# Spacing out the Pool engine's embedding gathers with small scratch memsets

A Trainium2 kernel in raw Bass, reviewed for correctness before it was run.

## The reference

~~~python
import numpy as np
import jax
import jax.numpy as jnp
def _softmax(x, axis=-1):
    return jax.nn.softmax(x, axis=axis)
def _gelu(x):
    return jax.nn.gelu(x, approximate=True)
def _silu(x):
    return jax.nn.silu(x)
def _sigmoid(x):
    return jax.nn.sigmoid(x)
def _layernorm(x, axis=-1, eps=1e-05):
    m = jnp.mean(x, axis=axis, keepdims=True)
    v = jnp.var(x, axis=axis, keepdims=True)
    return (x - m) / jnp.sqrt(v + eps)
def _scatter_add(tgt, idx, src, axis=0):
    return tgt.at[idx].add(src)
def _segment_sum(src, seg, n):
    return jax.ops.segment_sum(src, seg, n)
kernel_name = 'mk_dlrm_tower_d1_rec_r8_83852e'
def setup_inputs(seed: int=0):
    np.random.seed(seed)
    _w = jnp.asarray
    def _rec_inputs():
        import jax
        import jax.numpy as jnp
        _tk = jax.random.key(seed)
        dense_ctx = jax.random.normal(jax.random.fold_in(_tk, 190), (2048, 16), jnp.float32)
        ids = jnp.stack([jax.random.randint(jax.random.fold_in(_tk, 200 + f), (2048,), 0, v, jnp.int32) for f, v in enumerate([125000, 1000, 1250, 1000, 125000, 125000, 1250, 12500, 12500, 12500, 1000, 1250, 1000, 12500, 12500, 1250, 1000, 12500, 1250, 1000, 1000, 1000, 1250, 1000, 1000, 12500, 1250, 1000, 1000, 1000, 1000, 1000, 1000, 1000, 1250, 12500, 1000, 1000, 1000])], axis=1)
        tbl_0 = 0.05 * jax.random.normal(jax.random.fold_in(_tk, 500 + 0), (125000, 64), jnp.float32)
        tbl_1 = 0.05 * jax.random.normal(jax.random.fold_in(_tk, 500 + 1), (1000, 64), jnp.float32)
        tbl_2 = 0.05 * jax.random.normal(jax.random.fold_in(_tk, 500 + 2), (1250, 64), jnp.float32)
        tbl_3 = 0.05 * jax.random.normal(jax.random.fold_in(_tk, 500 + 3), (1000, 64), jnp.float32)
        tbl_4 = 0.05 * jax.random.normal(jax.random.fold_in(_tk, 500 + 4), (125000, 64), jnp.float32)
        tbl_5 = 0.05 * jax.random.normal(jax.random.fold_in(_tk, 500 + 5), (125000, 64), jnp.float32)
        tbl_6 = 0.05 * jax.random.normal(jax.random.fold_in(_tk, 500 + 6), (1250, 64), jnp.float32)
        tbl_7 = 0.05 * jax.random.normal(jax.random.fold_in(_tk, 500 + 7), (12500, 64), jnp.float32)
        tbl_8 = 0.05 * jax.random.normal(jax.random.fold_in(_tk, 500 + 8), (12500, 64), jnp.float32)
        tbl_9 = 0.05 * jax.random.normal(jax.random.fold_in(_tk, 500 + 9), (12500, 64), jnp.float32)
        tbl_10 = 0.05 * jax.random.normal(jax.random.fold_in(_tk, 500 + 10), (1000, 64), jnp.float32)
        tbl_11 = 0.05 * jax.random.normal(jax.random.fold_in(_tk, 500 + 11), (1250, 64), jnp.float32)
        tbl_12 = 0.05 * jax.random.normal(jax.random.fold_in(_tk, 500 + 12), (1000, 64), jnp.float32)
        tbl_13 = 0.05 * jax.random.normal(jax.random.fold_in(_tk, 500 + 13), (12500, 64), jnp.float32)
        tbl_14 = 0.05 * jax.random.normal(jax.random.fold_in(_tk, 500 + 14), (12500, 64), jnp.float32)
        tbl_15 = 0.05 * jax.random.normal(jax.random.fold_in(_tk, 500 + 15), (1250, 64), jnp.float32)
        tbl_16 = 0.05 * jax.random.normal(jax.random.fold_in(_tk, 500 + 16), (1000, 64), jnp.float32)
        tbl_17 = 0.05 * jax.random.normal(jax.random.fold_in(_tk, 500 + 17), (12500, 64), jnp.float32)
        tbl_18 = 0.05 * jax.random.normal(jax.random.fold_in(_tk, 500 + 18), (1250, 64), jnp.float32)
        tbl_19 = 0.05 * jax.random.normal(jax.random.fold_in(_tk, 500 + 19), (1000, 64), jnp.float32)
        tbl_20 = 0.05 * jax.random.normal(jax.random.fold_in(_tk, 500 + 20), (1000, 64), jnp.float32)
        tbl_21 = 0.05 * jax.random.normal(jax.random.fold_in(_tk, 500 + 21), (1000, 64), jnp.float32)
        tbl_22 = 0.05 * jax.random.normal(jax.random.fold_in(_tk, 500 + 22), (1250, 64), jnp.float32)
        tbl_23 = 0.05 * jax.random.normal(jax.random.fold_in(_tk, 500 + 23), (1000, 64), jnp.float32)
        tbl_24 = 0.05 * jax.random.normal(jax.random.fold_in(_tk, 500 + 24), (1000, 64), jnp.float32)
        tbl_25 = 0.05 * jax.random.normal(jax.random.fold_in(_tk, 500 + 25), (12500, 64), jnp.float32)
        tbl_26 = 0.05 * jax.random.normal(jax.random.fold_in(_tk, 500 + 26), (1250, 64), jnp.float32)
        tbl_27 = 0.05 * jax.random.normal(jax.random.fold_in(_tk, 500 + 27), (1000, 64), jnp.float32)
        tbl_28 = 0.05 * jax.random.normal(jax.random.fold_in(_tk, 500 + 28), (1000, 64), jnp.float32)
        tbl_29 = 0.05 * jax.random.normal(jax.random.fold_in(_tk, 500 + 29), (1000, 64), jnp.float32)
        tbl_30 = 0.05 * jax.random.normal(jax.random.fold_in(_tk, 500 + 30), (1000, 64), jnp.float32)
        tbl_31 = 0.05 * jax.random.normal(jax.random.fold_in(_tk, 500 + 31), (1000, 64), jnp.float32)
        tbl_32 = 0.05 * jax.random.normal(jax.random.fold_in(_tk, 500 + 32), (1000, 64), jnp.float32)
        tbl_33 = 0.05 * jax.random.normal(jax.random.fold_in(_tk, 500 + 33), (1000, 64), jnp.float32)
        tbl_34 = 0.05 * jax.random.normal(jax.random.fold_in(_tk, 500 + 34), (1250, 64), jnp.float32)
        tbl_35 = 0.05 * jax.random.normal(jax.random.fold_in(_tk, 500 + 35), (12500, 64), jnp.float32)
        tbl_36 = 0.05 * jax.random.normal(jax.random.fold_in(_tk, 500 + 36), (1000, 64), jnp.float32)
        tbl_37 = 0.05 * jax.random.normal(jax.random.fold_in(_tk, 500 + 37), (1000, 64), jnp.float32)
        tbl_38 = 0.05 * jax.random.normal(jax.random.fold_in(_tk, 500 + 38), (1000, 64), jnp.float32)
        _rk = jax.random.fold_in(_tk, 7)
        W_top1 = 0.0363456 * jax.random.normal(jax.random.fold_in(_tk, 801), (757, 512), jnp.float32)
        W_top2 = 0.0441942 * jax.random.normal(jax.random.fold_in(_tk, 802), (512, 256), jnp.float32)
        W_top3 = 0.0625 * jax.random.normal(jax.random.fold_in(_tk, 803), (256, 1), jnp.float32)
        b_top1 = jnp.zeros((512,), jnp.float32)
        b_top2 = jnp.zeros((256,), jnp.float32)
        return (dense_ctx, ids, tbl_0, tbl_1, tbl_2, tbl_3, tbl_4, tbl_5, tbl_6, tbl_7, tbl_8, tbl_9, tbl_10, tbl_11, tbl_12, tbl_13, tbl_14, tbl_15, tbl_16, tbl_17, tbl_18, tbl_19, tbl_20, tbl_21, tbl_22, tbl_23, tbl_24, tbl_25, tbl_26, tbl_27, tbl_28, tbl_29, tbl_30, tbl_31, tbl_32, tbl_33, tbl_34, tbl_35, tbl_36, tbl_37, tbl_38, W_top1, b_top1, W_top2, b_top2, W_top3)
    dense_ctx, ids, tbl_0, tbl_1, tbl_2, tbl_3, tbl_4, tbl_5, tbl_6, tbl_7, tbl_8, tbl_9, tbl_10, tbl_11, tbl_12, tbl_13, tbl_14, tbl_15, tbl_16, tbl_17, tbl_18, tbl_19, tbl_20, tbl_21, tbl_22, tbl_23, tbl_24, tbl_25, tbl_26, tbl_27, tbl_28, tbl_29, tbl_30, tbl_31, tbl_32, tbl_33, tbl_34, tbl_35, tbl_36, tbl_37, tbl_38, W_top1, b_top1, W_top2, b_top2, W_top3 = _rec_inputs()
    def _L0_rec_setup():
        import jax, jax.numpy as jnp
        import numpy as np
        NUM_FIELDS = 39
        _ROW, _COL = np.triu_indices(NUM_FIELDS, k=1)
        key = jax.random.key(seed)
        x = jax.random.normal(key, (2048, NUM_FIELDS, 64), dtype=jnp.float32)
        return {'x': x}
    _L0_rec_all = _L0_rec_setup()
    _L0_rec_in = {k: v for k, v in _L0_rec_all.items() if k in ()}
    del _L0_rec_all
    return {'dense_ctx': dense_ctx, 'ids': ids, 'tbl_0': tbl_0, 'tbl_1': tbl_1, 'tbl_2': tbl_2, 'tbl_3': tbl_3, 'tbl_4': tbl_4, 'tbl_5': tbl_5, 'tbl_6': tbl_6, 'tbl_7': tbl_7, 'tbl_8': tbl_8, 'tbl_9': tbl_9, 'tbl_10': tbl_10, 'tbl_11': tbl_11, 'tbl_12': tbl_12, 'tbl_13': tbl_13, 'tbl_14': tbl_14, 'tbl_15': tbl_15, 'tbl_16': tbl_16, 'tbl_17': tbl_17, 'tbl_18': tbl_18, 'tbl_19': tbl_19, 'tbl_20': tbl_20, 'tbl_21': tbl_21, 'tbl_22': tbl_22, 'tbl_23': tbl_23, 'tbl_24': tbl_24, 'tbl_25': tbl_25, 'tbl_26': tbl_26, 'tbl_27': tbl_27, 'tbl_28': tbl_28, 'tbl_29': tbl_29, 'tbl_30': tbl_30, 'tbl_31': tbl_31, 'tbl_32': tbl_32, 'tbl_33': tbl_33, 'tbl_34': tbl_34, 'tbl_35': tbl_35, 'tbl_36': tbl_36, 'tbl_37': tbl_37, 'tbl_38': tbl_38, 'W_top1': W_top1, 'b_top1': b_top1, 'W_top2': W_top2, 'b_top2': b_top2, 'W_top3': W_top3}
def reference(dense_ctx, ids, tbl_0, tbl_1, tbl_2, tbl_3, tbl_4, tbl_5, tbl_6, tbl_7, tbl_8, tbl_9, tbl_10, tbl_11, tbl_12, tbl_13, tbl_14, tbl_15, tbl_16, tbl_17, tbl_18, tbl_19, tbl_20, tbl_21, tbl_22, tbl_23, tbl_24, tbl_25, tbl_26, tbl_27, tbl_28, tbl_29, tbl_30, tbl_31, tbl_32, tbl_33, tbl_34, tbl_35, tbl_36, tbl_37, tbl_38, W_top1, b_top1, W_top2, b_top2, W_top3):
    import jax
    import jax.numpy as jnp
    def _L0_rec_ref(x):
        import jax, jax.numpy as jnp
        import numpy as np
        NUM_FIELDS = 39
        _ROW, _COL = np.triu_indices(NUM_FIELDS, k=1)
        s = jnp.sum(x, axis=-1)
        return s[:, _ROW] * s[:, _COL]
    e = jnp.stack([tbl_0[ids[:, 0]], tbl_1[ids[:, 1]], tbl_2[ids[:, 2]], tbl_3[ids[:, 3]], tbl_4[ids[:, 4]], tbl_5[ids[:, 5]], tbl_6[ids[:, 6]], tbl_7[ids[:, 7]], tbl_8[ids[:, 8]], tbl_9[ids[:, 9]], tbl_10[ids[:, 10]], tbl_11[ids[:, 11]], tbl_12[ids[:, 12]], tbl_13[ids[:, 13]], tbl_14[ids[:, 14]], tbl_15[ids[:, 15]], tbl_16[ids[:, 16]], tbl_17[ids[:, 17]], tbl_18[ids[:, 18]], tbl_19[ids[:, 19]], tbl_20[ids[:, 20]], tbl_21[ids[:, 21]], tbl_22[ids[:, 22]], tbl_23[ids[:, 23]], tbl_24[ids[:, 24]], tbl_25[ids[:, 25]], tbl_26[ids[:, 26]], tbl_27[ids[:, 27]], tbl_28[ids[:, 28]], tbl_29[ids[:, 29]], tbl_30[ids[:, 30]], tbl_31[ids[:, 31]], tbl_32[ids[:, 32]], tbl_33[ids[:, 33]], tbl_34[ids[:, 34]], tbl_35[ids[:, 35]], tbl_36[ids[:, 36]], tbl_37[ids[:, 37]], tbl_38[ids[:, 38]]], axis=1)
    z = _L0_rec_ref(e)
    z = z.reshape(z.shape[0], -1)
    h = jnp.concatenate([z, dense_ctx], axis=1)
    h = jnp.maximum(h @ W_top1 + b_top1, 0.0)
    h = jnp.maximum(h @ W_top2 + b_top2, 0.0)
    y = h @ W_top3
    return y
_drawn_inputs = setup_inputs
def setup_inputs(seed=0):
    import zlib
    import numpy as np
    out = dict(_drawn_inputs(seed))
    spreads = {'b_top1': (0.0, 0.1), 'b_top2': (0.0, 0.1)}
    factors = {}
    for name, (base, spread) in spreads.items():
        noise = np.random.default_rng([zlib.crc32(name.encode()), seed]).standard_normal(out[name].shape)
        drawn = base * np.exp(spread * noise) if base else spread * noise
        out[name] = jnp.asarray(drawn.astype(out[name].dtype))
    for name, factor in factors.items():
        out[name] = (out[name] * factor).astype(out[name].dtype)
    return out
~~~

## The kernel before

This version passed the check below.

Parts that the change does not touch are left out, as marked.

~~~python
from contextlib import ExitStack
import concourse.bass as bass
from concourse import mybir
ALU = mybir.AluOpType
ACT = mybir.ActivationFunctionType
AX = mybir.AxisListType
F32 = mybir.dt.float32
BF16 = mybir.dt.bfloat16
F32R = mybir.dt.float32r
I32 = mybir.dt.int32
P = 128
BATCH = 2048
CHUNK = 512
CHUNKS = BATCH // CHUNK
TILES = CHUNK // P
DIM = 64
FIELDS = 39
DENSE = 16
VOCAB = [125000, 1000, 1250, 1000, 125000, 125000, 1250, 12500, 12500, 12500, 1000, 1250, 1000, 12500, 12500,
         1250, 1000, 12500, 1250, 1000, 1000, 1000, 1250, 1000, 1000, 12500, 1250, 1000, 1000, 1000, 1000,
         1000, 1000, 1000, 1250, 12500, 1000, 1000, 1000]
SHELVES = 125
W8, W10, WMID = 8, 10, 100
F8 = [f for f in range(FIELDS) if VOCAB[f] == SHELVES * W8]
F10 = [f for f in range(FIELDS) if VOCAB[f] == SHELVES * W10]
EARLY = F8 + F10
MIDDLE = [f for f in range(FIELDS) if VOCAB[f] == SHELVES * WMID]
LARGE = [f for f in range(FIELDS) if VOCAB[f] > SHELVES * WMID]
NE, NA, NB = len(EARLY), len(MIDDLE), len(LARGE)
NL = NA + NB
ORDER = EARLY + MIDDLE + LARGE
SUMMED = (1, 4, 5, 5)
NMID = max(SUMMED)
ROW_SUMMED = (1, 3)
PAIR_SUMMED = tuple(m for m in range(NMID) if m not in ROW_SUMMED)
LANE = 32
PER_GROUP = P // LANE
GROUPS = NE // PER_GROUP
GROUP_W = [W8 if ORDER[g * PER_GROUP] in F8 else W10 for g in range(GROUPS)]
G8 = GROUP_W.count(W8)
BATCHES = [(0, 3), (3, G8), (G8, GROUPS)]
PARTS = 3
PAIR_ROWS = 16
PIECES = 4
STAGES = 4
STAGE_COLS = PAIR_ROWS * WMID
SLOT_COLS = WMID // PIECES
SLOT_HALVES = [(0, 13), (13, SLOT_COLS)]
LANE_PLAN = [[0, 1, 6], [2, 3, 6], [4, 5]]
ONE_ROW = 3 * LANE + PARTS * NA
RE = 3 * LANE
NQ = 2 * NB
NBCOL = NQ + DENSE + 1
RB = PARTS * NBCOL
KCH = 6
KROWS = [126, 126, 126, 126, 126, P]
SELECTS = ["FE", 0, 1, 2, "FL", 3, 4, "F5", 5]
SEL_ROWS = {"FE": 126, 0: 126, 1: 126, 2: 126, "FL": 126, 3: 126, 4: 126, "F5": P, 5: P}
SEL_DEPTH = {"FE": RE, 0: RE, 1: RE, 2: RE, "FL": P, 3: P, 4: RE, "F5": P, 5: RB}
H1, H2 = 512, 256
M1, M2 = H1 // P, H2 // P
ROUND = 12582912.0
C_PART, C_J8, C_J10, C_INV, C_OFF, C_NEGW, C_B2 = range(7)
O_W3 = C_B2 + M2
O_BAND = O_W3 + M2 * LANE
BAND = 2 * PAIR_ROWS + LANE - 2
NFC = O_BAND + BAND
O_ID = 0
O_LANES = O_ID + P
O_SUM = O_LANES + GROUPS * P
O_SEL = O_SUM + 8 * LANE
O_SLOT = O_SEL + len(SELECTS) * P
NBC = O_SLOT + WMID
HOTS = 8
ROW_RING = 2 * TILES
ZS, ZRING = 3, 4
SPREAD_FIELDS = {0: NE, 1: 4 * PER_GROUP}
SPREAD = [(c, f) for c in (0, 1) for f in list(range(SPREAD_FIELDS[c])) + list(range(NE, NE + SUMMED[c]))]
SLOT_SPREAD = 2
SLOTS_BY_DVE = (4, 5, 6)
def mid_row(c, i):
    return c * LANE + NE + i if i < 4 else NE + SUMMED[0] + sum(max(n - 4, 0) for n in SUMMED[:c]) + i - 4
def build_tower(nc, ids_rows, ids_cols, dense_rows, early_tabs, mid_tabs, gathered, w1, w2, fconst, bconst, out):
    with ExitStack() as ctx:
        def sb(name, shape, dt):
            return ctx.enter_context(nc.sbuf_tensor(name, shape, dt))
        def ps(name):
            return ctx.enter_context(nc.psum_tensor(name, [P, CHUNK], F32))
        def sem(name):
            return ctx.enter_context(nc.semaphore(name))
        shelf_dram = nc.dram_tensor("shelf_scratch", (CHUNKS, LANE, CHUNK), BF16, kind="Internal").ap()
        slot_dram = nc.dram_tensor("slot_scratch", (PER_GROUP, CHUNKS, LANE // PER_GROUP, CHUNK), BF16, kind="Internal").ap()
        fc = sb("fc", [P, NFC], F32)
        bc = sb("bc", [P, NBC], BF16)
        shelf_h = sb("shelf_h", [P, CHUNK], BF16)
        slot_h = sb("slot_h", [P, CHUNK], BF16)
        idc = sb("idc", [P, CHUNKS * TILES, NL], I32)
        mid_shelf = sb("mid_shelf", [P, CHUNKS * TILES, NMID], F32)
        mid_slot = sb("mid_slot", [P, CHUNKS * TILES, NMID], F32)
        stage = sb("stage", [P, STAGES, STAGE_COLS], F32)
        tparts = sb("tparts", [P, NE, LANE], BF16)
        trest = sb("trest", [P, 3 * PER_GROUP * W8], F32)
        mid_rest = sb("mid_rest", [P, WMID], F32)
        mid_sums = sb("mid_sums", [P, max(len(ROW_SUMMED), 1), WMID], F32)
        mparts = sb("mparts", [P, NMID, PARTS, WMID], BF16)
        mid_picked = sb("mid_picked", [P, 2, NMID, WMID], F32)
        hots = sb("hots", [P, HOTS, PER_GROUP, CHUNK], BF16)
        mid_hots = sb("mid_hots", [P, NMID, CHUNK], BF16)
        slot_b = sb("slot_b", [P, GROUPS, CHUNK], BF16)
        picked = sb("picked", [P, GROUPS, CHUNK], BF16)
        rows = sb("rows", [P, ROW_RING, NL, DIM], F32)
        asum = sb("asum", [P, TILES, NA], F32)
        arest = sb("arest", [P, TILES, NA], F32)
        aparts = sb("aparts", [P, TILES, P], BF16)
        bsum = sb("bsum", [P, TILES, NQ], F32)
        brest = sb("brest", [P, TILES, NQ], F32)
        bparts = sb("bparts", [P, CHUNKS * TILES, PARTS, NBCOL], BF16)
        dense = sb("dense", [P, CHUNKS * TILES, DENSE + 1], F32)
        s = sb("s", [P, 2, CHUNK], BF16)
        s_b = sb("s_b", [P, CHUNK], BF16)
        factors = sb("factors", [P, 3, CHUNK], F32)
        z = sb("z", [P, ZS, CHUNK], F32)
        z_hi = sb("z_hi", [P, ZRING, CHUNK], F32R)
        z_lo = sb("z_lo", [P, ZRING, CHUNK], F32R)
        w1_hi = sb("w1_hi", [P, KCH, H1], F32R)
        w1_lo = sb("w1_lo", [P, KCH, H1], F32R)
        w2_hi = sb("w2_hi", [P, M1, H2], F32R)
        w2_lo = sb("w2_lo", [P, M1, H2], F32R)
        h1_hi = sb("h1_hi", [P, M1, CHUNK], F32R)
        h1_lo = sb("h1_lo", [P, M1, CHUNK], F32R)
        h2 = sb("h2", [P, M2, CHUNK], F32)
        y_sb = sb("y_sb", [P, CHUNKS, P], F32)
        w1_early = rows[:, TILES:, :, :].rearrange("p t k d -> p (t k d)")[:, 0:(KCH - 1) * H1]
        w1_raw = [w1_early[:, k * H1:(k + 1) * H1] for k in range(KCH - 1)] + [y_sb[:, :, :].rearrange("p c n -> p (c n)")]
        w2_raw = h2[:, :, :].rearrange("p a (k n) -> p (a k) n", n=H2)
        idr = z[:, 0, :].bitcast(I32)
        shelf_f = z[:, 1, :]
        ident = bc[:, O_ID:O_ID + P]
        slots = bc[:, O_SLOT:NBC]
        ph = [ps(f"ph{m}") for m in range(M1)]
        G0, G1, S0, S1 = ps("g0"), ps("g1"), ps("s0"), ps("s1")
        SEL_BANKS = [S0, S1]
        ids_in = sem("ids_in")
        fc_in = sem("fc_in")
        bc1_in = sem("bc1_in")
        bc2_in = sem("bc2_in")
        bc3_in = sem("bc3_in")
        idc_in = sem("idc_in")
        dense_in = sem("dense_in")
        w1_in = sem("w1_in")
        w1_last_in = sem("w1_last_in")
        w2_in = sem("w2_in")
        stage_in = [sem(f"stage_in{i}") for i in range(STAGES)]
        hots_in = [sem(f"hots_in{i}") for i in range(HOTS)]
        mid_hots_in = sem("mid_hots_in")
        slots_in = [sem(f"slots_in{n}") for n in range(PER_GROUP)]
        shelf_out = sem("shelf_out")
        slot_out = sem("slot_out")
        rows_a_in = [sem(f"rows_a_in{t}") for t in range(ROW_RING)]
        rows_b_in = [sem(f"rows_b_in{t}") for t in range(ROW_RING)]
        y_out = sem("y_out")
        cleared = sem("cleared")
        ids_calc = sem("ids_calc")
        shelf_ready = sem("shelf_ready")
        slot_ready = sem("slot_ready")
        mid_ids_calc = sem("mid_ids_calc")
        dense_calc = sem("dense_calc")
        table_calc = sem("table_calc")
        mid_calc = sem("mid_calc")
        a_calc = sem("a_calc")
        b_calc = sem("b_calc")
        w1_rounded = sem("w1_rounded")
        w1_split = sem("w1_split")
        w2_rounded = sem("w2_rounded")
        w2_split = sem("w2_split")
        shelf_spread = sem("shelf_spread")
        shelf_copied = sem("shelf_copied")
        slot_spread = sem("slot_spread")
        slot_copied = sem("slot_copied")
        slot_copied_dve = sem("slot_copied_dve")
        table_summed = sem("table_summed")
        mid_summed = sem("mid_summed")
        rows_summed = sem("rows_summed")
        hot_ready = sem("hot_ready")
        mid_hot_ready = sem("mid_hot_ready")
        looked_up = sem("looked_up")
        picked_ready = sem("picked_ready")
        lanes_summed = sem("lanes_summed")
        early_ready = sem("early_ready")
        mid_looked_up = sem("mid_looked_up")
        mid_picked_ready = sem("mid_picked_ready")
        a_summed = sem("a_summed")
        b_summed = sem("b_summed")
        a_turned = sem("a_turned")
        b_turned = sem("b_turned")
        late_a_ready = sem("late_a_ready")
        late_b_ready = sem("late_b_ready")
        selected = sem("selected")
        factor_ready = sem("factor_ready")
        z_ready = sem("z_ready")
        z_high_ready = sem("z_high_ready")
        z_low_ready = sem("z_low_ready")
        l1_done = sem("l1_done")
        h1_done = sem("h1_done")
        h1_high_ready = sem("h1_high_ready")
        h1_low_ready = sem("h1_low_ready")
        l2_done = sem("l2_done")
        h2_ready = sem("h2_ready")
        y_done = sem("y_done")
        y_ready = sem("y_ready")
        def spread_count(c, f):
            return SPREAD.index((c, f)) + 1
        def slot_count(c, g):
            return c * GROUPS + g + 1 - sum(c > 0 or x < g for x in SLOTS_BY_DVE)
        def spread_group(c, g):
            return c < 2 and g * PER_GROUP < SPREAD_FIELDS[c]
        def hot_loads(c, g):
            u = c * GROUPS + g
            return sum(not spread_group(v // GROUPS, v % GROUPS) for v in range(u % HOTS, u + 1, HOTS))
        def mid_picks(c, t, a):
            return sum(SUMMED[:c]) * TILES + t * SUMMED[c] + a
        def mid_loads(c):
            return 16 * sum(1 + (SUMMED[x] > 4) for x in range(2, c + 1))
        def rows_a(c):
            return 16 * sum(NA - SUMMED[x] for x in range(c % 2, c + 1, 2))
        def rows_b(c):
            return 16 * NB * (c // 2 + 1)
        def selects(c, which):
            return c * len(SELECTS) + SELECTS.index(which) + 1
        block = ctx.enter_context(nc.Block())
        @block.sync
        def _(sp):
            def load_ids():
                sp.dma_start(idr, ids_rows).then_inc(ids_in, 16)
            def load_dense():
                sp.dma_start(dense[:, :, :], dense_rows).then_inc(dense_in, 16)
            def load_select():
                sp.dma_start(bc[:, O_SUM:], bconst[:, O_SUM:]).then_inc(bc3_in, 16)
            def load_lanes():
                sp.dma_start(bc[:, O_LANES:O_SUM], bconst[:, O_LANES:O_SUM]).then_inc(bc2_in, 16)
            def load_table(b, q):
                n, w = b * PIECES + q, early_tabs[b].shape[1] // (STAGES * PAIR_ROWS - 1)
                if n >= STAGES:
                    sp.wait_ge(table_summed, n - STAGES + 1)
                a, e = q * PAIR_ROWS * w, min((q + 1) * PAIR_ROWS * w, early_tabs[b].shape[1])
                sp.dma_start(stage[:, q, 0:e - a], early_tabs[b][:, a:e]).then_inc(stage_in[q], 16)
            def load_middle(m, q):
                if m == 0:
                    sp.wait_ge(table_summed, (len(BATCHES) - 1) * PIECES + q + 1)
                elif m - 1 in ROW_SUMMED:
                    sp.wait_ge(rows_summed, 2 * (ROW_SUMMED.index(m - 1) * PIECES + q + 1))
                else:
                    sp.wait_ge(mid_summed, PAIR_SUMMED.index(m - 1) * PIECES + q + 1)
                a, e = q * STAGE_COLS, min((q + 1) * STAGE_COLS, mid_tabs[m].shape[1])
                sp.dma_start(stage[:, q, 0:e - a], mid_tabs[m][:, a:e]).then_inc(stage_in[q], 16)
            def load_weights():
                sp.dma_start(w1_early, w1[:, 0:(KCH - 1) * H1]).then_inc(w1_in, 16)
                sp.dma_start(w1_raw[KCH - 1], w1[:, (KCH - 1) * H1:]).then_inc(w1_last_in, 16)
            def load_weights2():
                sp.dma_start(w2_raw, w2).then_inc(w2_in, 16)
            def store_ids():
                sp.wait_ge(slot_ready, 1)
                sp.dma_start(shelf_dram.rearrange("c f n -> (c f) n"), shelf_h[:, :]).then_inc(shelf_out, 16)
                for lane in range(PER_GROUP):
                    sp.dma_start(slot_dram[lane].rearrange("c g n -> (c g) n"), slot_h[lane:P:PER_GROUP, :]
                                 ).then_inc(slot_out, 16)
            def load_shelves(c, g):
                u = c * GROUPS + g
                sp.wait_ge(looked_up, u - HOTS + 1)
                sp.wait_ge(shelf_out, 16)
                sp.dma_start(hots[:, u % HOTS, :, :],
                             shelf_dram[c:c + 1, g * PER_GROUP:(g + 1) * PER_GROUP, :]
                             .rearrange("c f n -> c (f n)").partition_broadcast(P)).then_inc(hots_in[u % HOTS], 16)
            def load_mid_shelves(c):
                if SUMMED[c - 1]:
                    sp.wait_ge(mid_looked_up, (4, 8, 12, 16)[c - 1])
                sp.wait_ge(shelf_out, 16)
                n = min(SUMMED[c], 4)
                sp.dma_start(mid_hots[:, 0:n, :],
                             shelf_dram[c:c + 1, NE:NE + n, :]
                             .rearrange("c f n -> c (f n)").partition_broadcast(P)).then_inc(mid_hots_in, 16)
                if SUMMED[c] > 4:
                    a = mid_row(c, 4)
                    sp.dma_start(mid_hots[:, 4:SUMMED[c], :],
                                 shelf_dram[0:1, a:a + SUMMED[c] - 4, :]
                                 .rearrange("c f n -> c (f n)").partition_broadcast(P)).then_inc(mid_hots_in, 16)
            def load_slots(c):
                sp.wait_ge(picked_ready, c * GROUPS)
                sp.wait_ge(slot_out, 16 * PER_GROUP)
                for lane in range(PER_GROUP):
                    sp.dma_start(slot_b[lane * LANE:(lane + 1) * LANE, :, :],
                                 slot_dram[lane, c:c + 1, 0:GROUPS, :].partition_broadcast(LANE)).then_inc(slots_in[lane], 16)
            def store_y(c):
                sp.wait_ge(y_ready, c + 1)
                sp.dma_start(out[c * TILES:(c + 1) * TILES, :], y_sb[0:P:LANE, c, :]).then_inc(y_out, 16)
            load_ids()
            load_table(0, 0)
            load_table(0, 1)
            load_table(0, 2)
            load_table(0, 3)
            load_lanes()
            load_table(1, 0)
            load_table(1, 1)
            load_table(1, 2)
            load_table(1, 3)
            load_table(2, 0)
            load_table(2, 1)
            load_table(2, 2)
            load_table(2, 3)
            load_select()
            load_weights()
            load_weights2()
            store_ids()
            load_dense()
            load_middle(0, 0)
            load_middle(0, 1)
            load_middle(0, 2)
            load_middle(0, 3)
            load_middle(1, 0)
            load_middle(1, 1)
            load_middle(1, 2)
            load_middle(1, 3)
            load_middle(2, 0)
            load_middle(2, 1)
            load_middle(2, 2)
            load_middle(2, 3)
            load_shelves(1, 4)
            load_shelves(1, 5)
            load_shelves(1, 6)
            load_middle(3, 0)
            load_middle(3, 1)
            load_middle(3, 2)
            load_middle(3, 3)
            load_middle(4, 0)
            load_middle(4, 1)
            load_middle(4, 2)
            load_middle(4, 3)
            load_shelves(2, 0)
            load_shelves(2, 1)
            load_shelves(2, 2)
            load_shelves(2, 3)
            load_shelves(2, 4)
            load_shelves(2, 5)
            load_shelves(2, 6)
            load_slots(2)
            load_mid_shelves(2)
            load_shelves(3, 0)
            load_shelves(3, 1)
            load_shelves(3, 2)
            load_shelves(3, 3)
            load_mid_shelves(3)
            load_slots(3)
            load_shelves(3, 4)
            load_shelves(3, 5)
            load_shelves(3, 6)
            store_y(0)
            store_y(1)
            store_y(2)
            store_y(3)
            sp.wait_ge(y_out, 16 * CHUNKS)
        @block.gpsimd
        def _(pool):
            def fetch_a(c, t):
                n = c * TILES + t
                if c == 1 and t == 0:
                    pool.wait_ge(w1_split, KCH - 1)
                if c >= 2:
                    pool.wait_ge(a_summed, n - ROW_RING + 1)
                for i in range(SUMMED[c], NA):
                    pool.indirect_dma_start(rows[:, n % ROW_RING, i, :], None, gathered[i],
                                            bass.IndirectOffsetOnAxis(ap=idc[:, n, i:i + 1], axis=0)
                                            ).then_inc(rows_a_in[n % ROW_RING], 16)
            def fetch_b(c, t):
                n = c * TILES + t
                if c >= 2:
                    pool.wait_ge(b_summed, n - ROW_RING + 1)
                for i in range(NA, NL):
                    pool.indirect_dma_start(rows[:, n % ROW_RING, i, :], None, gathered[i],
                                            bass.IndirectOffsetOnAxis(ap=idc[:, n, i:i + 1], axis=0)
                                            ).then_inc(rows_b_in[n % ROW_RING], 16)
            pool.memset(tparts[:, :, :], 0.0)
            pool.memset(aparts[:, :, 0:ONE_ROW], 0.0)
            pool.memset(aparts[:, :, ONE_ROW:], 1.0)
            pool.memset(bparts[:, :, :, :], 0.0).then_inc(cleared, 1)
            pool.wait_ge(idc_in, 16)
            for c in range(CHUNKS):
                for t in range(TILES):
                    fetch_a(c, t)
                for t in range(TILES):
                    fetch_b(c, t)
        @block.vector
        def _(dve):
            def ids():
                dve.wait_ge(ids_in, 16)
                dve.wait_ge(fc_in, 16)
                dve.tensor_scalar(shelf_f, idr, fc[:, C_INV:C_INV + 1], fc[:, C_OFF:C_OFF + 1], ALU.mult,
                                  ALU.add).then_inc(ids_calc, 1)
                dve.wait_ge(ids_calc, 1)
                dve.tensor_scalar(shelf_h[:, :], shelf_f, ROUND, ROUND, ALU.add, ALU.subtract).then_inc(shelf_ready, 1)
                dve.wait_ge(shelf_ready, 1)
                dve.scalar_tensor_tensor(out=slot_h[:, :], in0=shelf_h[:, :], scalar=fc[:, C_NEGW:C_NEGW + 1],
                                         in1=idr, op0=ALU.mult, op1=ALU.add).then_inc(slot_ready, 1)
            def mid_ids():
                dve.wait_ge(idc_in, 16)
                dve.tensor_scalar(mid_shelf[:, :, :], idc[:, :, 0:NMID], 1.0 / WMID, 0.5 / WMID - 0.5, ALU.mult,
                                  ALU.add).then_inc(mid_ids_calc, 1)
                dve.wait_ge(mid_ids_calc, 1)
                dve.tensor_scalar(mid_shelf[:, :, :], mid_shelf[:, :, :], ROUND, ROUND, ALU.add,
                                  ALU.subtract).then_inc(mid_ids_calc, 1)
                dve.wait_ge(mid_ids_calc, 2)
                dve.scalar_tensor_tensor(out=mid_slot[:, :, :], in0=mid_shelf[:, :, :], scalar=-float(WMID),
                                         in1=idc[:, :, 0:NMID], op0=ALU.mult, op1=ALU.add).then_inc(mid_ids_calc, 1)
            def split(value, rest, part, calc, base):
                dve.tensor_copy(part(0), value).then_inc(calc, 1)
                dve.wait_ge(calc, base + 1)
                dve.tensor_tensor(rest, value, part(0), ALU.subtract).then_inc(calc, 1)
                dve.wait_ge(calc, base + 2)
                dve.tensor_copy(part(1), rest).then_inc(calc, 1)
                dve.wait_ge(calc, base + 3)
                dve.tensor_tensor(part(2), rest, part(1), ALU.subtract).then_inc(calc, 1)
            def split_dense():
                dve.wait_ge(dense_in, 16)
                dve.wait_ge(cleared, 1)
                split(dense[:, :, :], dense[:, :, :], lambda i: bparts[:, :, i, NQ:], dense_calc, 0)
            def split_tables(b):
                g, e = BATCHES[b]
                fa, fb, w = g * PER_GROUP, e * PER_GROUP, GROUP_W[g]
                n = (fb - fa) * w
                dve.wait_ge(cleared, 1)
                dve.wait_ge(table_summed, (b + 1) * PIECES)
                split(ph[b][0:SHELVES, 0:n].rearrange("p (f w) -> p f w", w=w),
                      trest[0:SHELVES, 0:n].rearrange("p (f w) -> p f w", w=w),
                      lambda i: tparts[0:SHELVES, fa:fb, i * w:(i + 1) * w], table_calc, 4 * b)
            def row_sum(m, q, x):
                n = ROW_SUMMED.index(m)
                a, e = SLOT_HALVES[x]
                dve.wait_ge(stage_in[q], 16 * (len(BATCHES) + m + 1))
                dve.tensor_reduce(mid_sums[0:SHELVES, n, q * SLOT_COLS + a:q * SLOT_COLS + e],
                                  stage[0:SHELVES, q, a * DIM:e * DIM].rearrange("p (w d) -> p w d", d=DIM), AX.X,
                                  ALU.add).then_inc(rows_summed, 1)
            def split_rows(m):
                n = ROW_SUMMED.index(m)
                dve.wait_ge(rows_summed, 2 * (n + 1) * PIECES)
                split(mid_sums[0:SHELVES, n, :], mid_rest[0:SHELVES, :],
                      lambda i: mparts[0:SHELVES, m, i, :], mid_calc, 4 * m)
            def split_mid(m, bank):
                dve.wait_ge(mid_summed, (PAIR_SUMMED.index(m) + 1) * PIECES)
                split(bank[0:SHELVES, 0:WMID], mid_rest[0:SHELVES, :],
                      lambda i: mparts[0:SHELVES, m, i, :], mid_calc, 4 * m)
            def split_w1(k):
                dve.wait_ge(w1_rounded, k + 1)
                dve.tensor_tensor(w1_lo[:, k, :], w1_raw[k], w1_hi[:, k, :].bitcast(F32),
                                  ALU.subtract).then_inc(w1_split, 1)
            def split_w2():
                dve.wait_ge(w2_rounded, 1)
                dve.tensor_tensor(w2_lo[:, :, :], w2_raw, w2_hi[:, :, :].bitcast(F32),
                                  ALU.subtract).then_inc(w2_split, 1)
            def hot(c, g):
                u = c * GROUPS + g
                if spread_group(c, g):
                    dve.wait_ge(shelf_copied, spread_count(c, (g + 1) * PER_GROUP - 1))
                else:
                    dve.wait_ge(hots_in[u % HOTS], 16 * hot_loads(c, g))
                dve.tensor_scalar(hots[0:SHELVES, u % HOTS, :, :], hots[0:SHELVES, u % HOTS, :, :],
                                  fc[0:SHELVES, C_PART:C_PART + 1], None, ALU.is_equal).then_inc(hot_ready, 1)
            def mid_hot(c):
                if c < 2:
                    dve.wait_ge(shelf_copied, spread_count(c, NE + SUMMED[c] - 1))
                else:
                    dve.wait_ge(mid_hots_in, mid_loads(c))
                dve.tensor_scalar(mid_hots[0:SHELVES, 0:SUMMED[c], :], mid_hots[0:SHELVES, 0:SUMMED[c], :],
                                  fc[0:SHELVES, C_PART:C_PART + 1], None, ALU.is_equal).then_inc(mid_hot_ready, 1)
            def slot_copy(c, g, bank):
                dve.wait_ge(slot_spread, c * GROUPS + g + 1)
                dve.tensor_copy(slot_b[:, g, :], bank[:, :]).then_inc(slot_copied_dve, 1)
            def pick(c, g, bank):
                if c == 0 and g in SLOTS_BY_DVE:
                    dve.wait_ge(slot_copied_dve, SLOTS_BY_DVE.index(g) + 1)
                elif c < SLOT_SPREAD:
                    dve.wait_ge(slot_copied, slot_count(c, g))
                elif g == 0:
                    for lane in range(PER_GROUP):
                        dve.wait_ge(slots_in[lane], 16 * (c - SLOT_SPREAD + 1))
                if c and g == 0:
                    dve.wait_ge(lanes_summed, c)
                dve.wait_ge(looked_up, c * GROUPS + g + 1)
                j = C_J8 if GROUP_W[g] == W8 else C_J10
                dve.scalar_tensor_tensor(out=picked[:, g, :], in0=slot_b[:, g, :], scalar=fc[:, j:j + 1],
                                         in1=bank[:, :], op0=ALU.is_equal, op1=ALU.mult).then_inc(picked_ready, 1)
            def mid_pick(c, t, a, b, bank, n):
                dve.wait_ge(mid_ids_calc, 3)
                dve.wait_ge(bc3_in, 16)
                if c and t == 0 and a == 0:
                    dve.wait_ge(a_calc, 4 * c)
                dve.wait_ge(mid_looked_up, n)
                for i in range(a, b):
                    dve.scalar_tensor_tensor(out=mid_picked[:, n % 2, i, :], in0=slots,
                                             scalar=mid_slot[:, c * TILES + t, i:i + 1],
                                             in1=bank[:, (i - a) * WMID:(i - a + 1) * WMID], op0=ALU.is_equal,
                                             op1=ALU.mult, accum_out=asum[:, t, i:i + 1]
                                             ).then_inc(mid_picked_ready, 1)
            def sum_a(c, t):
                slot, n = (c * TILES + t) % ROW_RING, SUMMED[c]
                dve.wait_ge(rows_a_in[slot], rows_a(c))
                dve.tensor_reduce(asum[:, t, n:NA], rows[:, slot, n:NA, :], AX.X, ALU.add).then_inc(a_summed, 1)
            def sum_b(c, t):
                slot = (c * TILES + t) % ROW_RING
                dve.wait_ge(rows_b_in[slot], rows_b(c))
                dve.tensor_reduce(bsum[:, t, 0:NB], rows[:, slot, NA:, :], AX.X, ALU.add).then_inc(b_summed, 1)
            def split_a(c):
                dve.wait_ge(cleared, 1)
                dve.wait_ge(a_summed, (c + 1) * TILES)
                if SUMMED[c]:
                    dve.wait_ge(mid_picked_ready, mid_picks(c, TILES, 0))
                if c:
                    dve.wait_ge(a_turned, c)
                split(asum[:, :, :], arest[:, :, :], lambda i: aparts[:, :, RE + i * NA:RE + (i + 1) * NA], a_calc, 4 * c)
            def split_b(c):
                dve.wait_ge(b_summed, (c + 1) * TILES)
                dve.tensor_tensor(bsum[:, :, NB:NB + 2], bsum[:, :, 0:1].to_broadcast([P, TILES, 2]), bsum[:, :, 1:3],
                                  ALU.mult).then_inc(b_calc, 1)
                dve.tensor_tensor(bsum[:, :, NB + 2:NQ], bsum[:, :, 1:2], bsum[:, :, 2:3], ALU.mult
                                  ).then_inc(b_calc, 1)
                dve.wait_ge(b_calc, 6 * c + 2)
                tiles = slice(c * TILES, (c + 1) * TILES)
                split(bsum[:, :, :], brest[:, :, :], lambda i: bparts[:, tiles, i, 0:NQ], b_calc, 6 * c + 2)
            def multiply(c, k):
                n = c * KCH + k
                f = 0 if k < 3 else 1 if k < 5 else 2
                at = selects(c, k)
                if n >= ZS:
                    dve.wait_ge(z_low_ready, n - ZS + 1)
                dve.wait_ge(factor_ready, c * 3 + f + 1)
                dve.wait_ge(selected, at)
                dve.tensor_tensor(z[0:KROWS[k], n % ZS, :], factors[0:KROWS[k], f, :],
                                  SEL_BANKS[(at - 1) % 2][0:KROWS[k], :], ALU.mult).then_inc(z_ready, 1)
            def z_low(c, k):
                n = c * KCH + k
                dve.wait_ge(z_high_ready, n + 1)
                dve.tensor_tensor(z_lo[0:KROWS[k], n % ZRING, :], z[0:KROWS[k], n % ZS, :],
                                  z_hi[0:KROWS[k], n % ZRING, :].bitcast(F32), ALU.subtract).then_inc(z_low_ready, 1)
            def h1_low(c, m):
                dve.wait_ge(h1_high_ready, c * M1 + m + 1)
                dve.scalar_tensor_tensor(out=h1_lo[:, m, :], in0=ph[m][:, :], scalar=0.0,
                                         in1=h1_hi[:, m, :].bitcast(F32), op0=ALU.max, op1=ALU.subtract
                                         ).then_inc(h1_low_ready, 1)
            mid_ids()
            ids()
            hot(0, 0)
            split_tables(0)
            pick(0, 0, G1)
            sum_a(0, 0)
            hot(0, 1)
            split_tables(1)
            slot_copy(0, 4, G1)
            hot(0, 2)
            pick(0, 1, G0)
            slot_copy(0, 5, G1)
            hot(0, 3)
            pick(0, 2, G0)
            hot(0, 4)
            pick(0, 3, G1)
            sum_a(0, 1)
            split_tables(2)
            hot(0, 5)
            pick(0, 4, G1)
            slot_copy(0, 6, G0)
            pick(0, 5, G1)
            hot(0, 6)
            split_w1(0)
            split_w1(1)
            split_w1(2)
            pick(0, 6, G0)
            split_w1(3)
            split_w2()
            sum_a(0, 2)
            split_w1(4)
            mid_hot(0)
            split_w1(5)
            split_dense()
            multiply(0, 0)
# ... lines 582 to 1689 left out
def kernel(**inputs):
# ... lines 1691 to 1695 left out
    def dram(name, a):
        a = np.ascontiguousarray(a)
        arrays[name] = a
        return nc.dram_tensor(name, a.shape, mybir.dt.from_np(a.dtype), kind="ExternalInput").ap()
# ... lines 1700 to 1731 left out
    out = nc.dram_tensor("out", (CHUNKS * TILES, P), F32, kind="ExternalOutput").ap()
# ... lines 1733 to 1738 left out
~~~

## The change

The Pool queue issues 116 indirect gathers for the middle and large embedding tables, and issuing them back to back floods the DMA engines that also serve the SP loads. The change adds a small BF16 scratch tile, `idle`, and clears it on Pool after every gather. Each clear takes Pool a short fixed time, so the gathers leave at a steadier pace and the other loads get their turn. No data path, semaphore count or result is meant to change.

~~~diff
--- before.py
+++ after.py
@@ -72,8 +72,9 @@
 O_SLOT = O_SEL + len(SELECTS) * P
 NBC = O_SLOT + WMID
 HOTS = 8
 ROW_RING = 2 * TILES
+PAUSE = 224
 ZS, ZRING = 3, 4
 SPREAD_FIELDS = {0: NE, 1: 4 * PER_GROUP}
 SPREAD = [(c, f) for c in (0, 1) for f in list(range(SPREAD_FIELDS[c])) + list(range(NE, NE + SUMMED[c]))]
 SLOT_SPREAD = 2
@@ -91,8 +92,9 @@
         shelf_dram = nc.dram_tensor("shelf_scratch", (CHUNKS, LANE, CHUNK), BF16, kind="Internal").ap()
         slot_dram = nc.dram_tensor("slot_scratch", (PER_GROUP, CHUNKS, LANE // PER_GROUP, CHUNK), BF16, kind="Internal").ap()
         fc = sb("fc", [P, NFC], F32)
         bc = sb("bc", [P, NBC], BF16)
+        idle = sb("idle", [P, PAUSE], BF16)
         shelf_h = sb("shelf_h", [P, CHUNK], BF16)
         slot_h = sb("slot_h", [P, CHUNK], BF16)
         idc = sb("idc", [P, CHUNKS * TILES, NL], I32)
         mid_shelf = sb("mid_shelf", [P, CHUNKS * TILES, NMID], F32)
@@ -369,16 +371,18 @@
                 for i in range(SUMMED[c], NA):
                     pool.indirect_dma_start(rows[:, n % ROW_RING, i, :], None, gathered[i],
                                             bass.IndirectOffsetOnAxis(ap=idc[:, n, i:i + 1], axis=0)
                                             ).then_inc(rows_a_in[n % ROW_RING], 16)
+                    pool.memset(idle[:, :], 0.0)
             def fetch_b(c, t):
                 n = c * TILES + t
                 if c >= 2:
                     pool.wait_ge(b_summed, n - ROW_RING + 1)
                 for i in range(NA, NL):
                     pool.indirect_dma_start(rows[:, n % ROW_RING, i, :], None, gathered[i],
                                             bass.IndirectOffsetOnAxis(ap=idc[:, n, i:i + 1], axis=0)
                                             ).then_inc(rows_b_in[n % ROW_RING], 16)
+                    pool.memset(idle[:, :], 0.0)
             pool.memset(tparts[:, :, :], 0.0)
             pool.memset(aparts[:, :, 0:ONE_ROW], 0.0)
             pool.memset(aparts[:, :, ONE_ROW:], 1.0)
             pool.memset(bparts[:, :, :, :], 0.0).then_inc(cleared, 1)
~~~

## The check

The check is the build for the chip, then a run in the instruction-level simulator with its race detector on. The run must end, and the outputs must be finite and agree with the reference within bounds. The ways it can end:

A. it passes
B. a data race: two accesses to the same memory (SBUF, PSUM or DRAM) that nothing orders, a PSUM bank conflict among them
C. a semaphore race: a wait that different increments can meet, or an increment or clear that is not ordered with a wait and can change what the wait sees
D. deadlock or hang: instructions wait on each other for ever, whether the build finds the cycle, the simulator stops, or the run times out
E. NaN or inf turns up in an output or on the way
F. wrong values: finite, but they differ from the reference by more than the check allows
G. a read of memory that was never written or still holds another tile's data, or an access out of bounds
H. the build refuses the kernel: no space, an operand or instruction that the hardware rules do not allow, or a check of the builder such as low-precision accumulation
I. the chip stops the program with an error

## The review, before the run

The doubtful point is the new buffer itself. `idle` is `[P, PAUSE]` BF16. Its only writer is `pool.memset(idle[:, :], 0.0)`, and nothing reads it. RAW and WAR hazards therefore cannot arise, and an uninitialised read is impossible. What remains is write after write.

Gathers per chunk are `4*(NA - SUMMED[c]) + 4*NB`, with NA = 8, NB = 3 and SUMMED = (1, 4, 5, 5). That gives 40 + 28 + 24 + 24 = 116. So 116 memsets write the same 448 bytes per partition, with no `.then_inc` and no wait on their own completion.

All 116 come from one engine in program order and write the same constant to the same partitions. The Trainium skill's GPSIMD page says each core takes its own 16 partitions of every instruction and starts the next after finishing its share. Its warning concerns reading partitions that a different core wrote. Here core k overwrites only what core k wrote, and an indirect DMA issue stands between any two memsets. On the machine these writes are ordered.

A detector that demands a semaphore for every same-engine overlap would still object. The old code offers no unsynchronised same-engine overwrite as a precedent. Where DVE reuses `z`, it waits on its own `z_low_ready`. The dump buffer `mid_picked` alternates over `n % 2`. The first two `aparts` memsets are disjoint. This place deserves the least trust.

Completion order on Pool is already relied upon. `cleared` is incremented only by the fourth initial memset, yet it covers `tparts` and `aparts` too. The new memsets come after it and do not change that.

**Space.** Adding up the `sb(...)` tensors gives about 211,528 bytes per partition. The largest are `hots` 32,768, `stage` 25,600, `rows` 22,528, and `w1_hi` and `w1_lo` at 12,288 each. Rounding each tensor to 32 bytes adds 56, and `idle` adds 448, for about 212,032. The Trainium skill's SBUF page leaves roughly 208 KiB, or 212,992 bytes, after descriptor scratch. It fits with under 1 KiB to spare.

**Semaphores.** The gathers keep their increments:
- `rows_a_in[n % ROW_RING]` receives 16 for each of `NA - SUMMED[c]` gathers, which matches `rows_a(c)`.
- `rows_b_in` receives 48 per visit, which matches `rows_b(c)`.
- The new memsets increment nothing, so no wait can be met by the wrong event.

**Ring reuse.**
- `fetch_a` still waits `a_summed >= n - ROW_RING + 1` from chunk 2, and `fetch_b` does the same with `b_summed`.
- The weight image aliased onto `rows[:, TILES:]` is still protected by `pool.wait_ge(w1_split, KCH - 1)` before the first gather of chunk 1.
- Each memset stands after its DMA and touches neither `rows` nor `idc`, so descriptor inputs and destinations are untouched.

**Deadlock.** The memsets wait on nothing. Pool's waits keep their order, so the wait graph is the old one. Slower gathers delay `sum_a` and `sum_b`, but no semaphore depends on elapsed time. About 116 short memsets add tens of microseconds to Pool at most.

**Port contention.** Pool and DVE share an SBUF port pair, so a memset may stall behind a DVE two-port instruction, or the reverse. That costs time and changes no value.

**Operand rules.** A BF16 SBUF memset of 0.0 on Pool already appears for `tparts` and `bparts`. `PAUSE = 224` is even and the tile is dense over 128 partitions. PSUM is not involved.

**Numerics.** No arithmetic operand changes, so the outputs stay as in the version that passed.

Only two suspicions remain: the repeated unsynchronised overwrite of `idle`, and the thin SBUF margin. In-order execution on identical partitions closes the first for the hardware, though not with certainty for a strict checker. The sum above closes the second.

A 0.53, B 0.39, C 0.01, D 0.01, E 0.005, F 0.01, G 0.005, H 0.035, I 0.005

Forecast: A.

## The result

The version failed with a data race.

~~~text
RaceCondition: Single-core race (core 0)
WRITE(idle) without proper synchronization with prior op WRITE(idle) which is Pool instruction #10, but this WRITE is only synchronized with Pool instructions through #4.
Prior Instruction I-215 :  PL Memset out=[dt.bfloat16@idle_set:[[224, 128], [1, 224]]] mode=Const constant=0 
Current Instruction I-219 :  PL Memset out=[dt.bfloat16@idle_set:[[224, 128], [1, 224]]] mode=Const constant=0 
~~~

## The repair

A later version passed the same check. Against the failing version:

~~~diff
--- before.py
+++ after.py
@@ -177,18 +177,19 @@
         w2_split = sem("w2_split")
         shelf_spread = sem("shelf_spread")
         shelf_copied = sem("shelf_copied")
         slot_spread = sem("slot_spread")
         slot_copied = sem("slot_copied")
         slot_copied_dve = sem("slot_copied_dve")
         table_summed = sem("table_summed")
         mid_summed = sem("mid_summed")
         rows_summed = sem("rows_summed")
+        paused = sem("paused")
         hot_ready = sem("hot_ready")
         mid_hot_ready = sem("mid_hot_ready")
         looked_up = sem("looked_up")
         picked_ready = sem("picked_ready")
         lanes_summed = sem("lanes_summed")
         early_ready = sem("early_ready")
         mid_looked_up = sem("mid_looked_up")
         mid_picked_ready = sem("mid_picked_ready")
         a_summed = sem("a_summed")
@@ -356,38 +357,47 @@
             load_shelves(3, 5)
             load_shelves(3, 6)
             store_y(0)
             store_y(1)
             store_y(2)
             store_y(3)
             sp.wait_ge(y_out, 16 * CHUNKS)
         @block.gpsimd
         def _(pool):
+            def pause(c, t, i):
+                number = sum(TILES * (NL - SUMMED[x]) for x in range(c))
+                if i < NA:
+                    number += t * (NA - SUMMED[c]) + i - SUMMED[c]
+                else:
+                    number += TILES * (NA - SUMMED[c]) + t * NB + i - NA
+                if number:
+                    pool.wait_ge(paused, number)
+                pool.memset(idle[:, :], 0.0).then_inc(paused, 1)
             def fetch_a(c, t):
                 n = c * TILES + t
                 if c == 1 and t == 0:
                     pool.wait_ge(w1_split, KCH - 1)
                 if c >= 2:
                     pool.wait_ge(a_summed, n - ROW_RING + 1)
                 for i in range(SUMMED[c], NA):
                     pool.indirect_dma_start(rows[:, n % ROW_RING, i, :], None, gathered[i],
                                             bass.IndirectOffsetOnAxis(ap=idc[:, n, i:i + 1], axis=0)
                                             ).then_inc(rows_a_in[n % ROW_RING], 16)
-                    pool.memset(idle[:, :], 0.0)
+                    pause(c, t, i)
             def fetch_b(c, t):
                 n = c * TILES + t
                 if c >= 2:
                     pool.wait_ge(b_summed, n - ROW_RING + 1)
                 for i in range(NA, NL):
                     pool.indirect_dma_start(rows[:, n % ROW_RING, i, :], None, gathered[i],
                                             bass.IndirectOffsetOnAxis(ap=idc[:, n, i:i + 1], axis=0)
                                             ).then_inc(rows_b_in[n % ROW_RING], 16)
-                    pool.memset(idle[:, :], 0.0)
+                    pause(c, t, i)
             pool.memset(tparts[:, :, :], 0.0)
             pool.memset(aparts[:, :, 0:ONE_ROW], 0.0)
             pool.memset(aparts[:, :, ONE_ROW:], 1.0)
             pool.memset(bparts[:, :, :, :], 0.0).then_inc(cleared, 1)
             pool.wait_ge(idc_in, 16)
             for c in range(CHUNKS):
                 for t in range(TILES):
                     fetch_a(c, t)
                 for t in range(TILES):
~~~

## Which parts matter

Each of these was run through the same check:

- only the part of the repair at lines 186 to 186 (from `hot_ready = sem("hot_ready")`) of the failing version: failed with a data race, as before
- the repair without its part at lines 375 to 375 (from `pool.memset(idle[:, :], 0.0)`) of the failing version: failed with a data race, as before
- the repair without its part at lines 384 to 384 (from `pool.memset(idle[:, :], 0.0)`) of the failing version: failed with a data race, as before

## Why

The fault is the line `pool.memset(idle[:, :], 0.0)`, added once in `fetch_a` and once in `fetch_b`. Each memset writes the whole of `idle`. None carries a `.then_inc`, and no wait on Pool names the completion of an earlier one.

The four chunks issue 40 + 28 + 24 + 24 = 116 gathers, so there are 116 such writes of the same bytes. The check did not take order in the Pool queue as an ordering between these writes. It wants a wait that implies the earlier write has finished.

The message says exactly this. The second `WRITE(idle)` is "only synchronized with Pool instructions through #4", while the earlier `WRITE(idle)` is Pool instruction #10. Both instructions are printed as memsets of `[[224, 128], [1, 224]]`, the full `idle` tile.

Four memsets stand at the head of the Pool program, and the fourth increments `cleared`. No Pool compute instruction after it increments anything. The tool's numbering is not spelled out. How Pool came to be synchronized through #4 is not visible in the printed lines, nor is the loop trip of I-215 or I-219.

The waits Pool does have, `idc_in`, `w1_split`, `a_summed` and `b_summed`, do not wait on an idle memset. The gathers do not help either. Their increments go to `rows_a_in` and `rows_b_in`, and none of them marks the completion of an idle memset.

The repair declares `paused` and moves the memset into `pause(c, t, i)`. That function waits for as many increments as there are earlier memsets of `idle` and then issues `pool.memset(idle[:, :], 0.0).then_inc(paused, 1)`.

The counts hold:
- Earlier chunks contribute `TILES * (NL - SUMMED[x])`, which with NL = 11 is 40, 28 and 24 before the last chunk.
- Within a chunk, all `fetch_a` trips come first, at `NA - SUMMED[c]` each. Then come the `fetch_b` trips, at `NB` each.
- The number is therefore the running index of the memset, from 0 to 115. Each wait is met by the previous memset's increment and by nothing else.

Every overwrite now follows the completion of the write before it. This is a real ordering and not a mask. It also makes Pool wait for each pause to finish before the next, and the cost of that is not run.

The runs of parts decide what is needed:
- Declaring the semaphore alone leaves the race.
- Leaving out the replacement in `fetch_a` leaves a race, and so does leaving it out in `fetch_b`. Both call sites are needed.
- The messages of those partial runs are not printed. The counts also stop matching in the two versions with one call site. With no paused memset in `fetch_a`, for example, the first `fetch_b` pause would wait for 28 increments that never come. Only the race was reported.

Removing the two memsets, `idle` and `PAUSE` would return the earlier version, which passed. The gathers, `rows`, their semaphores and the SBUF budget have no part in this failure.

## On a chip

Very likely only the checker objects: nothing reads `idle`, and every write stores the same constant. The Trainium skill's GPSIMD page says each Pool core keeps its own 16 partitions and starts the next instruction after finishing its share, and it warns of stale reads across cores, which do not occur here. This rests on that page and on the code; no chip run is shown.

## The review in hindsight

The review named the cause and chose another letter. It singled out `idle` as the place deserving the least trust and counted 116 writes with no `.then_inc`. It also wrote that "The old code offers no unsynchronised same-engine overwrite as a precedent."

The wrong step was to put A above B on the strength of "In-order execution on identical partitions closes the first for the hardware, though not with certainty for a strict checker". The forecast was about the check, whose race detector was stated to be on, but the argument given against the suspicion was about the silicon. The words "an indirect DMA issue stands between any two memsets" added weight they could not carry, since no wait on Pool names the earlier memset's completion.

The code already pointed the other way. In `split`, the overwrite of `rest` by a later call stands after `dve.wait_ge(calc, base + 1)`, which covers the earlier call's work on the same engine. `mid_ids` waits on `mid_ids_calc` between its own DVE steps.

The remark that `cleared` covers the earlier Pool memsets was sound. It concerns an increment that DVE waits on. The idle memsets had no increment at all. The SBUF, semaphore and deadlock checks were not contradicted by the result.

## What to carry to other kernels

When a change adds a Pool instruction that writes a scratch buffer repeatedly, look for a wait or an explicit drain between each pair of successive writes, even if they come from one engine, store the same constant and are never read. Here the race detector did not accept Pool queue order alone; it accepted a semaphore that each write increments and the next one waits on. Check that every place that writes the buffer joins the chain: leaving out either call site brought a race back.
